# A change to a kernel

A Trainium2 kernel in raw Bass. Each change is traced through the code before it is run; then its result is given, and at the end why.

## The kernel

This version passes the check below. Parts that the changes do not touch are left out, as marked.

~~~python
from contextlib import ExitStack, contextmanager
import concourse.bass as bass
from concourse import mybir
P = 128
W = 512
F32 = mybir.dt.float32
F32R = mybir.dt.float32r
I32 = mybir.dt.int32
ALU = mybir.AluOpType
ACT = mybir.ActivationFunctionType
AX = mybir.AxisListType
B = 8
C = 512
CT = 1024
S = 512
INNER0 = 1024
INNER = 512
KV = 128
LAYERS = 3
PROJ = INNER0 + LAYERS * KV
KT = S // P
QT = S // P
CK = C // P
EPS = 1e-5
SUPPRESS = 20.0
DMA = 16
SHIFT = 96
BIAS = 64
def as_f32(ap):
    return ap.bitcast(F32)
def project_context(nc, name, ctx_t, weights, scratch, is_k):
    KC = CT // P
    VP = 3
    WB = PROJ // P if is_k else KT * VP
    NCH = KC // 2
    RAW = 4
    CHUNK_AT = {2 * j + 1: j for j in range(NCH)}
    with ExitStack() as mem:
        def sb(n, shape, dt):
            return mem.enter_context(nc.sbuf_tensor(f"{name}_{n}", shape, dt))
        def sem(n):
            return mem.enter_context(nc.semaphore(f"{name}_{n}"))
# ... lines 43 to 48 left out
        ps = mem.enter_context(nc.psum_tensor(f"{name}_ps", [P, 2, W], F32))
# ... lines 50 to 58 left out
        def chunk_view(j):
            return raw[:, j % RAW, 0:2 * S].rearrange("p (k s) -> p k s", k=2)
        def width(n):
            return W if is_k or n % VP < 2 else LAYERS * KV
        def raw_count(b, j):
            return b * (DMA * NCH // RAW) + DMA * (KC // RAW + j // RAW + 1)
        block = mem.enter_context(nc.Block())
        @block.gpsimd
        def _(pool):
            for credit in (taken, *stored):
                pool.sem_inc(credit, 1)
        @block.sync
        def _(sp):
            def load(b, place, j):
                sp.wait_ge(lo_done, place * NCH + KC + j + 1 - RAW)
                src = ctx_t[b].rearrange("(k p) s -> p k s", p=P)
                sp.dma_start(chunk_view(j), src[:, 2 * j:2 * j + 2, :]).then_inc(raw_in[j % RAW], DMA)
# ... lines 76 to 81 left out
            with sp.Fori(0, B // 2) as bb:
                for par in range(2):
                    b = bb * 2 + par
                    for n in range(WB):
# ... lines 86 to 92 left out
                        src = out[m % 2][:, :, 0:width(n)]
                        sp.dma_start(dst, as_f32(src) if is_k else src).then_inc(stored[m % 2], DMA)
                        if n in CHUNK_AT:
                            load((b + 1) % B, b + 1, CHUNK_AT[n])
# ... lines 97 to 99 left out
        def _(act):
            def round_chunk(place, par, j):
                act.wait_ge(raw_in[j % RAW], raw_count(place, j))
                act.activation(c_hi[par][:, 2 * j:2 * j + 2, :], chunk_view(j), ACT.Copy).then_inc(hi_done, 1)
            for k in range(KC):
                act.wait_ge(raw_in[k % RAW], DMA * (k // RAW + 1))
                act.activation(w_hi[:, k, :], raw[:, k % RAW, :], ACT.Copy).then_inc(hi_done, 1)
            for j in range(NCH):
                round_chunk(0, 0, j)
            with act.Fori(0, B // 2) as bb:
                for par in range(2):
                    b = bb * 2 + par
                    for n in range(WB):
# ... lines 113 to 115 left out
                        act.wait_ge(stored[m % 2], 1 + bb * (DMA * WB) + DMA * (m // 2))
                        act.activation(out[m % 2][:, 0, 0:w], ps[:, m % 2, 0:w], ACT.Copy).then_inc(out_hi, 1)
                        if n in CHUNK_AT:
                            round_chunk(b + 1, 1 - par, CHUNK_AT[n])
        @block.vector
        def _(dve):
            def rest_chunk(place, par, j):
                dve.wait_ge(hi_done, place * NCH + KC + j + 1)
                dve.tensor_tensor(c_lo[par][:, 2 * j:2 * j + 2, :], chunk_view(j),
                                  as_f32(c_hi[par][:, 2 * j:2 * j + 2, :]), ALU.subtract).then_inc(lo_done, 1)
            for k in range(KC):
                dve.wait_ge(hi_done, k + 1)
# ... lines 128 to 167 left out
    def __init__(self, layers, inner, head, shared_kv):
        self.layers = layers
        self.d = head
        self.T = inner // P
        self.H = P // head
        self.shared = shared_kv
        self.PASS = 4 * head // P
        self.NS = self.H // 2 * KT
        self.M = self.H * QT
        self.KHEADS = 1 if shared_kv else self.H
        assert self.M == 2 * self.NS and self.T % RING == 0
RING = 4
AHEAD = 3
def attention_layers(nc, name, kind, x_in, x_out, k_scratch, v_scratch, wq, wo, norm_w=None, bias=None):
    L, d, T, H, NS, M, PASS = kind.layers, kind.d, kind.T, kind.H, kind.NS, kind.M, kind.PASS
    N = L * B
    has_norm = norm_w is not None
    scale = d ** -0.5
    UT = T // RING
    PRE = (KT - 1, KT - 2) if has_norm else (KT,)
    SUMS = sum(PRE) - len(PRE)
    LATE = 1 if has_norm else 0
    XAT = (M - 1,) if has_norm else (3, M - 1)
    OUT_AT = (2, 3, 5, NS - 1) if has_norm else (1, 2, 3)
    PARTS, EARLY = 4, (3 if has_norm else 2)
    SPLIT_AT = T - AHEAD
    XT = CK if has_norm else CK // 2
    XC = CK // XT
    SQ = CK
    MS = 1 + PARTS
    EARLIER = 1 if has_norm else 0
    LOAD_AT = 2 if has_norm else 0
    RS = 4 if kind.shared else 1
    RES = 4 if kind.shared else 2
    UR = CK // RES
    with ExitStack() as mem:
        def sb(n, shape, dt):
            return mem.enter_context(nc.sbuf_tensor(f"{name}_{n}", shape, dt))
        def sem(n):
            return mem.enter_context(nc.semaphore(f"{name}_{n}"))
# ... lines 208 to 212 left out
        x_lo = sb("x_lo", [P, CK, S], F32R)
        x_raw = sb("x_raw", [P, XT, S], F32)
        x_res = sb("x_res", [P, RS, S], F32) if has_norm else x_raw[:, 1:2, :]
        qn_hi = sb("qn_hi", [P, S], F32R)
        qn_lo = sb("qn_lo", [P, S], F32R)
        a_hi = sb("a_hi", [P, T, S], F32R)
        a_lo = sb("a_lo", [P, T, S], F32R)
        q_ops = sb("q_ops", [P, RING, H, PASS, S], F32R)
        k_ops = sb("k_ops", [P, RING, kind.KHEADS, PASS, S], F32R)
        v = sb("v", [P, KT, P], F32)
        probs = sb("probs", [P, NS, 2, S], F32)
        sums = sb("sums", [P, H // 2, 2, S], F32) if has_norm else probs[:, 0:H // 2]
        stage = sb("stage", [P, 2, S], F32)
        results = sb("results", [P, RES, S], F32) if has_norm else stage
        max_cols = sb("max_cols", [P, P + QT], F32)
        ident = sb("ident", [P, P], F32)
        ones = sb("ones", [P, P if has_norm else d], F32)
        if has_norm:
            w_raw = sb("w_raw", [P, 1, 4 * W], F32)
            qf = sb("qf", [P, S], F32)
            inv = sb("inv", [P, S], F32)
            sq = sb("sq", [P, CK, S], F32)
            ms = sb("ms", [P, 2, S], F32)
            nw = sb("nw", [P, CK], F32)
        else:
            w_raw = probs[:, 0:4].rearrange("p (a b) c s -> p a (b c s)", a=2)
            bo_cols = sb("bo_cols", [P, C // P], F32)
            spare = probs[:, 0:4].rearrange("p a c s -> p (a c) s")
            hit = spare[0:1, 0:4, :]
            mrow, brow = spare[0:2, 4, :], spare[0:2, 5, :]
            key_no, key_no_i = spare[0:1, 6, :], spare[0:1, 7, :].bitcast(I32)
# ... lines 244 to 247 left out
        ps = mem.enter_context(nc.psum_tensor(f"{name}_ps", [P, 8, W], F32))
        OUTB, DENB = 6, 7
        TURNB, QB = 4, 5
        MAXB = (4, 5, 4, 5, 7, 4, 5, 7, 4, 5, 7, 4, 5, 4, 5, 4) if has_norm else (4, 5, 4, 5, 7, 4, 5, 4)
        SUMB = MAXB[(NS + 1) % M]
        OB = (4, 5, 2, 3)
# ... lines 254 to 265 left out
        x_split = sem("x_split")
        sq_step = sem("sq_step")
        ssum_done = sem("ssum_done")
        ms_step = sem("ms_step")
        inv_done = sem("inv_done")
        q_proj = sem("q_proj")
        q_taken = sem("q_taken")
        q_hi = sem("q_hi")
        q_lo = sem("q_lo")
        q_in = [sem(f"q_in{i}") for i in range(RING)]
        k_in = [sem(f"k_in{i}") for i in range(RING)]
        v_in = sem("v_in")
        smax = sem("smax")
        reduced = sem("reduced")
        turned = sem("turned")
        shifted = sem("shifted")
        scored = sem("scored")
        exped = sem("exped")
        pv = sem("pv")
        summed = sem("summed")
        den_done = sem("den_done")
        recip_done = sem("recip_done")
        normed = sem("normed")
        o_hi = sem("o_hi")
        o_lo = sem("o_lo")
        o_proj = sem("o_proj")
        res_in = [sem(f"res_in{i}") for i in range(RS)]
        added = sem("added")
        stored = [sem(f"stored{i}") for i in range(RES)]
        def bank(i):
            return ps[:, i, :]
        def last_use(n):
            return max(m for m in range(n) if MAXB[m] == MAXB[n])
        def k_head(h):
            return 0 if kind.shared else h
        def rows(p):
            return SHIFT if p == PASS - 1 else P
        def place(it, t):
            return (it + 1, t - T) if t >= T else (it, t)
        def ring_count(it, t):
            return it * UT + t // RING + 1
        WCH = 2 * T * P * CK // (4 * W)
        HALF = WCH // 2
        def chunk(w, c):
            src = w.rearrange("(k p) n -> p k n", p=P)
            n = src.shape[1] // HALF
            return src[:, (c % HALF) * n:(c % HALF + 1) * n, :]
        def raw_chunk(c, slot):
            n = (CK if c < HALF else T) // HALF
            return w_raw[:, slot, :].rearrange("p (k n) -> p k n", k=n), range((c % HALF) * n, (c % HALF + 1) * n)
        block = mem.enter_context(nc.Block())
        X0 = P - d
        @block.sync
        def _(sp):
            def load_k(it, t, n=None):
                s = t % RING
                b, l = (0, 0) if n is None else (n % B, n // B)
                for i, part in enumerate((0, 1, 0)):
                    at = (i * d) % P
                    dst = as_f32(k_ops[at:at + d, s, :, (i * d) // P, :])
                    if kind.shared:
                        src = k_scratch[b, INNER0 // P + l, part][t * d:(t + 1) * d, :]
                        src = src.rearrange("(h p) s -> p h s", h=1)
                    else:
                        src = k_scratch[b, t, part].rearrange("(h p) s -> p h s", h=H)
                    sp.dma_start(dst, src).then_inc(k_in[s], DMA)
            def load_q(it, t):
                s = t % RING
                sp.wait_ge(q_lo, it * T + t + 1)
                for h in range(H):
                    for i, part in enumerate((qn_hi, qn_hi, qn_lo)):
                        at = (i * d) % P
                        sp.dma_start(as_f32(q_ops[at:at + d, s, h, (i * d) // P, :]),
                                     as_f32(part[h * d:(h + 1) * d, :])).then_inc(q_in[s], DMA)
            def load_v(t, n=None):
                b, l = (0, 0) if n is None else (n % B, n // B)
                src = v_scratch[b].rearrange("k p n -> p k n")
                if kind.shared:
                    sp.dma_start(v[:, :, :], src[:, :, bass.ds(INNER0 + l * KV, KV)]).then_inc(v_in, DMA)
                else:
                    sp.dma_start(v[:, :, :], src[:, :, t * P:(t + 1) * P]).then_inc(v_in, DMA)
            def load_x(b, c):
                src = x_in[b].rearrange("(k p) s -> p k s", p=P)[:, c * XT:(c + 1) * XT, :]
                sp.dma_start(x_raw[:, :, :], src).then_inc(x_in_s, DMA)
            load_x(0, 0)
            if has_norm:
                sp.dma_start(nw[:, :], norm_w[0]).then_inc(nw_in, DMA)
                sp.dma_start(w_raw[:, 0, :].rearrange("p (k n) -> p k n", k=CK), chunk(wq[0], 0)).then_inc(w_in[0], DMA)
            else:
                sp.dma_start(bo_cols[:, :], bias["bo"]).then_inc(rows_in, DMA)
                for i, m in enumerate(("mask_a", "mask_b")):
                    sp.dma_start(spare[i:i + 1, 4, :], bias[m].rearrange("(a s) -> a s", a=1)).then_inc(rows_in, DMA)
                for i, m in enumerate(("tok_a", "tok_b")):
                    sp.dma_start(tok_i[:, 2 * i:2 * i + 2], bias[m].rearrange("(a s) -> a s", a=1))\
                        .then_inc(rows_in, DMA)
                for t in range(AHEAD):
                    load_k(0, t)
                sp.wait_ge(bias_rows, 6)
# ... lines 364 to 366 left out
                def spread(row):
                    n = row.shape[0]
                    return as_f32(row).rearrange("r (a s) -> r a s", a=1).broadcast_to((n, RING * H, S))
                q_rows = as_f32(q_ops[:, :, :, PASS - 1, :]).rearrange("p s h n -> p (s h) n")
                k_rows = as_f32(k_ops[:, :, :, PASS - 1, :]).rearrange("p s h n -> p (s h) n")
                sp.dma_start(q_rows[BIAS:BIAS + 2], spread(b_hi)).then_inc(rows_set, DMA)
                sp.dma_start(q_rows[BIAS + 2:BIAS + 4], spread(b_lo)).then_inc(rows_set, DMA)
# ... lines 374 to 381 left out
                        load_x(0, c - 1)
                    dst, ks = raw_chunk(c, c % 2)
                    sp.dma_start(dst, chunk((wq if c < HALF else wo)[0], c)).then_inc(w_in[c % 2], DMA)
            if has_norm:
                for t in range(AHEAD):
                    load_k(0, t)
            load_v(0)
            if has_norm:
                sp.wait_ge(x_split, 1)
                sp.wait_ge(sq_step, 1)
                load_x(1, 0)
                sp.wait_ge(w_split, 1)
                sp.dma_start(w_raw[:, 0, :].rearrange("p (k n) -> p k n", k=T), chunk(wo[0], 1))\
                    .then_inc(w_in[0], DMA)
            for t in range(AHEAD):
                load_q(0, t)
            with sp.Fori(0, N) as it:
                nxt = (it + 1) % N
                for t in range(T):
                    sp.wait_ge(scored, 1 + (it * T + t) * NS)
                    it_q, t_q = place(it, t + AHEAD)
                    load_k(it_q, t_q, it if t + AHEAD < T else nxt)
                    if t == LOAD_AT:
                        sp.wait_ge(x_split, (it + 1 + EARLIER) * XC)
                        for i in range(RES):
                            sp.wait_ge(stored[i], 1 + it * (UR * DMA))
                        load_x((it + 1 + EARLIER) % B, 0)
                    if t == 0 and has_norm:
                        with sp.If(it % B == B - 1):
                            sp.wait_ge(w_split, 2 * (it // B) + 2)
                            sp.dma_start(w_raw[:, 0, :].rearrange("p (k n) -> p k n", k=CK),
                                         chunk(wq[nxt // B], 0)).then_inc(w_in[0], DMA)
                            sp.dma_start(nw[:, :], norm_w[nxt // B]).then_inc(nw_in, DMA)
                    if t == LOAD_AT and has_norm:
                        with sp.If(it % B == B - 1):
                            sp.wait_ge(w_split, 2 * (it // B) + 3)
                            sp.dma_start(w_raw[:, 0, :].rearrange("p (k n) -> p k n", k=T),
                                         chunk(wo[nxt // B], 1)).then_inc(w_in[0], DMA)
                    if t == SPLIT_AT:
                        for c in range(1, XC):
                            sp.wait_ge(x_split, (it + 1) * XC + c)
                            load_x(nxt % B, c)
                    if t == T - 1:
                        src = x_in[it % B]
                        sp.wait_ge(added, CK + it * CK)
                        if not has_norm:
                            sp.wait_ge(x_split, (it + 2) * XC)
                        for o in range(RS):
                            sp.dma_start(x_res[:, o, :], src[o * P:(o + 1) * P, :]).then_inc(res_in[o], DMA)
                    if not kind.shared:
                        sp.wait_ge(pv, 1 + (it * T + t + 1) * KT)
                        load_v((t + 1) % T, it if t + 1 < T else nxt)
                    if t < T - 1:
                        load_q(it_q, t_q)
                if kind.shared:
                    sp.wait_ge(pv, 1 + (it + 1) * (T * KT))
                    load_v(0, nxt)
                for o in range(CK):
                    sp.wait_ge(added, CK + it * CK + o + 1)
                    sp.dma_start(x_out[it % B][o * P:(o + 1) * P, :], results[:, o % RES, :])\
                        .then_inc(stored[o % RES], DMA)
                    if o + RS < CK:
                        sp.dma_start(x_res[:, (o + RS) % RS, :],
                                     x_in[it % B][(o + RS) * P:(o + RS + 1) * P, :])\
                            .then_inc(res_in[(o + RS) % RS], DMA)
                load_q(it + 1, AHEAD - 1)
            for i in range(RES):
                sp.wait_ge(stored[i], 1 + N * UR * DMA)
            sp.wait_ge(x_in_s, (N + 1 + EARLIER) * XC * DMA)
            if has_norm:
                sp.wait_ge(w_in[0], (2 * L + 2) * DMA)
                sp.wait_ge(nw_in, (L + 1) * DMA)
            for t in range(AHEAD):
                sp.wait_ge(k_in[t], ring_count(N, t) * (3 * DMA))
                sp.wait_ge(q_in[t], ring_count(N, t) * (3 * H * DMA))
            sp.wait_ge(v_in, (N + 1 if kind.shared else N * T + 1) * DMA)
        @block.gpsimd
        def _(pool):
            for credit in (scored, pv, normed, *stored):
                pool.sem_inc(credit, 1)
            pool.sem_inc(added, CK)
            pool.memset(ident[:, :], 0.0).then_inc(consts, 1)
            pool.wait_ge(consts, 1)
            pool.affine_select(out=ident[:, :], in_=ident[:, :], compare_op=ALU.not_equal, fill=1.0, base=0,
                               pattern=[[-1, P]], channel_multiplier=1).then_inc(consts, 1)
            if not has_norm:
                pool.iota(key_no_i, pattern=[[1, S]], base=0, channel_multiplier=0).then_inc(consts, 1)
                pool.wait_ge(consts, 3)
                pool.memset(as_f32(k_ops[X0:SHIFT, :, :, PASS - 1, :]), 0.0).then_inc(consts, 1)
            def sum_squares(n):
                for k in range(1, CK):
                    pool.wait_ge(sq_step, n * SQ + k)
                    pool.tensor_tensor(sq[:, 0, :], sq[:, 0, :], sq[:, k, :], ALU.add).then_inc(sq_step, 1)
            def sum_probs(it, t):
                for i in range(1, max(PRE)):
                    for hp in (hp for hp in range(H // 2) if i < PRE[hp]):
                        n = i * (H // 2) + hp
                        if n == H // 2 and not has_norm:
                            pool.wait_ge(pv, 1 + (it * T + t) * KT + 1)
                        if i > 1:
                            pool.wait_ge(summed, (it * T + t) * SUMS + n - H + 1)
                        pool.wait_ge(exped, (it * T + t) * NS + n + 1)
                        pool.tensor_tensor(sums[:, hp], (probs if i == 1 else sums)[:, hp], probs[:, n], ALU.add)\
                            .then_inc(summed, 1)
            def rest_q(it, t):
                if has_norm:
                    pool.wait_ge(q_hi, it * T + t + 1)
                    pool.tensor_tensor(qn_lo[:, :], qf[:, :], as_f32(qn_hi[:, :]), ALU.subtract).then_inc(q_lo, 1)
            def rest_output(it, t):
                pool.wait_ge(o_hi, it * T + t + 1)
                pool.tensor_tensor(a_lo[:, t, :], stage[:, t % 2, :], as_f32(a_hi[:, t, :]), ALU.subtract)\
                    .then_inc(o_lo, 1)
            if has_norm:
# ... lines 495 to 499 left out
            with pool.Fori(0, N) as it:
                for t in range(T):
# ... lines 502 to 506 left out
                    if has_norm and t == T - 1:
                        sum_squares(it + 2)
                    rest_q(*place(it, t + AHEAD))
        @block.scalar
        def _(act):
            def round_chunk(c, slot, count, l=0):
                act.wait_ge(w_in[slot], count * DMA)
                raw, ks = raw_chunk(c, slot)
                if c < HALF and has_norm:
                    act.wait_ge(nw_in, (l + 1) * DMA)
                for i, k in enumerate(ks):
                    if c < HALF and has_norm:
                        ins = act.activation(wq_hi[:, k, :], raw[:, i, :], ACT.Copy, scale=nw[:, k:k + 1])
                    else:
                        ins = act.activation((wq_hi if c < HALF else wo_hi)[:, k, :], raw[:, i, :], ACT.Copy)
                ins.then_inc(w_rounded, 1)
            def round_x(n, c):
                act.wait_ge(x_in_s, (n * XC + c + 1) * DMA)
                act.activation(x_hi[:, c * XT:(c + 1) * XT, :], x_raw[:, :, :], ACT.Copy).then_inc(x_hi_done, 1)
            def squares(n):
                act.wait_ge(x_in_s, (n + 1) * DMA)
                act.activation(sq[:, :, :], x_raw[:, :, :], ACT.Square).then_inc(sq_step, 1)
            def inv_rms(n):
                act.wait_ge(ms_step, MS * (n + 1))
                act.activation(inv[:, :], ms[:, 1, :], ACT.Sqrt, scale=scale * scale).then_inc(inv_done, 1)
            def round_q(it, t, first=False):
                if has_norm:
                    act.wait_ge(q_taken, it * T + t + 1)
                else:
                    act.wait_ge(q_proj, it * T + t + 1)
                if not first:
                    it_p, t_p = (it, t - 1) if t > 0 else (it - 1, T - 1)
                    act.wait_ge(q_in[t_p % RING], ring_count(it_p, t_p) * (3 * H * DMA))
                if has_norm:
                    act.activation(qn_hi[:, :], qf[:, :], ACT.Copy).then_inc(q_hi, 1)
                else:
                    act.activation(qn_hi[:, :], bank(QB), ACT.Copy, scale=scale).then_inc(q_hi, 1)
            def shift(it, t):
                act.wait_ge(turned, it * T + t + 1)
                for h in range(H):
                    ins = act.activation(q_ops[SHIFT:SHIFT + 1, t % RING, h, PASS - 1, :],
                                         ps[32 * h:32 * h + 1, TURNB, :], ACT.Copy)
                ins.then_inc(shifted, 1)
            def round_output(it, t):
                act.wait_ge(normed, 1 + it * T + t + 1)
                act.activation(a_hi[:, t, :], stage[:, t % 2, :], ACT.Copy).then_inc(o_hi, 1)
            if has_norm:
                round_x(0, 0)
                squares(0)
                round_chunk(0, 0, 1)
                inv_rms(0)
            else:
                for c in range(HALF):
                    round_chunk(c, c % 2, c // 2 + 1)
                    if c < XC:
                        round_x(0, c)
            for t in range(AHEAD - LATE):
                round_q(0, t, first=(t == 0))
                if not has_norm and HALF + t < WCH:
                    round_chunk(HALF + t, (HALF + t) % 2, (HALF + t) // 2 + 1)
            if not has_norm:
                act.wait_ge(w_split, WCH)
            shift(0, 0)
            if has_norm:
                squares(1)
            with act.Fori(0, N) as it:
                for t in range(T):
                    for s in range(NS):
                        act.wait_ge(scored, 1 + (it * T + t) * NS + s + 1)
                        act.activation(probs[:, s], ps[:, 2 * (s % 2):2 * (s % 2) + 2, :], ACT.Exp)\
                            .then_inc(exped, 1)
                        if t == SPLIT_AT and s in ((3,) if has_norm else (1, 3)):
                            round_x(it + 1, 0 if has_norm else s // 2)
                        if has_norm and t == T - 1 and s == NS - 1:
                            squares(it + 2)
                        if has_norm and t == 1 and s == NS - 1:
                            act.wait_ge(q_taken, (it + 1) * T)
                            inv_rms(it + 1)
                        if has_norm and s == 1:
                            round_q(*place(it, t - 1 + AHEAD))
                        if t > 0 and s == NS // 2:
                            round_output(it, t - 1)
# ... lines 589 to 591 left out
                        if has_norm and t == SPLIT_AT and s == NS // 2:
                            with act.If(it % B == B - 1):
                                round_chunk(0, 0, 2 * (it // B) + 3, it // B + 1)
                    shift(*place(it, t + 1))
                    if not has_norm:
                        round_q(*place(it, t + AHEAD))
                    if t == T - 1:
                        round_output(it, t)
            if has_norm:
                round_q(N, AHEAD - 1)
        @block.vector
        def _(dve):
            dve.memset(max_cols[:, :], 0.0).then_inc(consts_v, 1)
            dve.memset(ones[:, :], 1.0).then_inc(consts_v, 1)
            dve.memset(as_f32(q_ops[X0:P, :, :, PASS - 1, :]), 0.0).then_inc(consts_v, 1)
            dve.memset(as_f32(k_ops[SHIFT:P, :, :, PASS - 1, :]), 1.0).then_inc(consts_v, 1)
            if not has_norm:
                dve.wait_ge(rows_in, 5 * DMA)
                dve.wait_ge(consts, 4)
                step = [0]
                def then(ins):
                    step[0] += 1
                    ins.then_inc(brow_step, 1)
                    dve.wait_ge(brow_step, step[0])
                then(dve.tensor_scalar(brow, mrow, -1.0, 1.0, ALU.mult, ALU.add))
                then(dve.tensor_scalar(mrow, brow, -SUPPRESS, None, ALU.mult))
                dve.tensor_copy(b_hi, mrow).then_inc(bias_rows, 1)
                dve.wait_ge(bias_rows, 1)
                dve.tensor_tensor(b_lo, mrow, as_f32(b_hi), ALU.subtract).then_inc(bias_rows, 1)
                then(dve.tensor_copy(tok[:, :], tok_i[:, :]))
                then(dve.tensor_scalar(tok_w[:, :], tok[:, :], 0.0, float(S), ALU.is_lt, ALU.mult))
# ... lines 623 to 631 left out
            def rest_chunk(c, slot, count):
                dve.wait_ge(w_rounded, count)
                raw, ks = raw_chunk(c, slot)
                hi, lo = (wq_hi, wq_lo) if c < HALF else (wo_hi, wo_lo)
                for i, k in enumerate(ks):
                    if c < HALF and has_norm:
                        ins = dve.scalar_tensor_tensor(out=lo[:, k, :], in0=raw[:, i, :], scalar=nw[:, k:k + 1],
                                                       in1=as_f32(hi[:, k, :]), op0=ALU.mult, op1=ALU.subtract)
                    else:
                        ins = dve.tensor_tensor(lo[:, k, :], raw[:, i, :], as_f32(hi[:, k, :]), ALU.subtract)
                ins.then_inc(w_split, 1)
            def mean_square(n):
                dve.wait_ge(ssum_done, n + 1)
                dve.tensor_scalar(ms[:, 0, :], bank(SUMB), 1.0 / C, EPS, ALU.mult, ALU.add).then_inc(ms_step, 1)
            def invert_mean_square(n, i):
                w = S // PARTS
                if i == 0:
                    dve.wait_ge(ms_step, MS * n + 1)
                dve.reciprocal(ms[:, 1, i * w:(i + 1) * w], ms[:, 0, i * w:(i + 1) * w]).then_inc(ms_step, 1)
            def take_q(it, t, first=False):
                if has_norm:
                    dve.wait_ge(q_proj, it * T + t + 1)
                    if not first:
                        dve.wait_ge(q_lo, it * T + t)
                    dve.wait_ge(inv_done, it + 1)
                    dve.tensor_tensor(qf[:, :], bank(QB), inv[:, :], ALU.mult).then_inc(q_taken, 1)
                else:
                    dve.wait_ge(q_hi, it * T + t + 1)
                    dve.scalar_tensor_tensor(out=qn_lo[:, :], in0=bank(QB), scalar=scale, in1=as_f32(qn_hi[:, :]),
                                             op0=ALU.mult, op1=ALU.subtract).then_inc(q_lo, 1)
            def reduce_max(it, t, n):
                dve.wait_ge(smax, (it * T + t) * M + n + 1)
                col = n % QT + 32 * (n // QT)
                dve.tensor_reduce(max_cols[:, col:col + 1], bank(MAXB[n]),
                                  AX.X, ALU.max, negate=True).then_inc(reduced, 1)
            def split_x(n, c):
                dve.wait_ge(x_hi_done, n * XC + c + 1)
                dve.tensor_tensor(x_lo[:, c * XT:(c + 1) * XT, :], x_raw[:, :, :],
                                  as_f32(x_hi[:, c * XT:(c + 1) * XT, :]), ALU.subtract).then_inc(x_split, 1)
            def reciprocals(it, t, parts):
                n = S // PARTS
                for i in parts:
                    if i == 0:
                        dve.wait_ge(den_done, it * T + t + 1)
                        if not has_norm and t < 2:
                            dve.wait_ge(stored[t], 1 + it * (2 * DMA))
                        if t >= 2:
                            dve.wait_ge(o_lo, it * T + t - 1)
                    dve.reciprocal(stage[:, t % 2, i * n:(i + 1) * n], bank(DENB)[:, i * n:(i + 1) * n])\
                        .then_inc(recip_done, 1)
            def normalise(it, t):
                dve.wait_ge(recip_done, (it * T + t + 1) * PARTS)
                dve.tensor_tensor(stage[:, t % 2, :], bank(OUTB), stage[:, t % 2, :], ALU.mult).then_inc(normed, 1)
            if has_norm:
                split_x(0, 0)
# ... lines 687 to 701 left out
            with dve.Fori(0, N) as it:
# ... lines 703 to 736 left out
                for o in range(CK):
# ... lines 738 to 742 left out
                    else:
                        ins = dve.scalar_tensor_tensor(out=results[:, o % RES, :], in0=bank(OB[o]),
                                                       scalar=bo_cols[:, o:o + 1], in1=x_res[:, o % RS, :],
                                                       op0=ALU.add, op1=ALU.add)
                    ins.then_inc(added, 1)
        @block.tensor
        def _(pe):
            bank_q = q_taken if has_norm else q_lo
            def sum_squares(n):
                pe.wait_ge(sq_step, (n + 1) * SQ)
                pe.matmul(bank(SUMB), ones[:, :], sq[:, 0, :], start=True, stop=True).then_inc(ssum_done, 1)
            def project_q(it, t, tiles=range(CK), first=False):
                if t == 0 and 0 in tiles:
                    pe.wait_ge(x_split, (it + 1) * XC)
                if t == 0 and 0 in tiles and has_norm:
                    pe.wait_ge(ms_step, MS * it + 1)
                    if not first:
                        pe.wait_ge(w_split, 2 * (it // B) + 1)
                for k in tiles:
                    for i, (w, x) in enumerate(((wq_hi, x_hi), (wq_hi, x_lo), (wq_lo, x_hi))):
                        last = pe.matmul(bank(QB), w[:, k, t * P:(t + 1) * P], x[:, k, :],
                                         start=(k == 0 and i == 0), stop=(k == CK - 1 and i == 2))
                if CK - 1 in tiles:
                    last.then_inc(q_proj, 1)
            def maxima(it, t, n):
                s = t % RING
                if n == 0:
                    pe.wait_ge(k_in[s], ring_count(it, t) * (3 * DMA))
                    pe.wait_ge(q_in[s], ring_count(it, t) * (3 * H * DMA))
                elif MAXB[n] in MAXB[:n]:
                    pe.wait_ge(reduced, (it * T + t) * M + last_use(n) + 1)
                h, q = n // QT, n % QT
                for p in range(PASS):
                    last = pe.matmul(bank(MAXB[n]), q_ops[0:rows(p), s, h, p, q * P:(q + 1) * P],
                                     k_ops[0:rows(p), s, k_head(h), p, :], start=(p == 0), stop=(p == PASS - 1))
                last.then_inc(smax, 1)
            def turn(it, t):
                pe.wait_ge(reduced, (it * T + t + 1) * M)
                for q in range(QT):
                    last = pe.transpose(ps[:, TURNB, q * P:(q + 1) * P], max_cols[:, q:q + P], ident[:, :])
                last.then_inc(turned, 1)
            def scores(it, t, n):
                s, kt, hp = t % RING, n // (H // 2), n % (H // 2)
                if n == 0:
                    pe.wait_ge(shifted, it * T + t + 1)
                if n >= 2:
                    pe.wait_ge(exped, (it * T + t) * NS + n - 1)
                for j in range(2):
                    h = 2 * hp + j
                    for p in range(PASS):
                        last = pe.matmul(bank(2 * (n % 2) + j), k_ops[:, s, k_head(h), p, kt * P:(kt + 1) * P],
                                         q_ops[:, s, h, p, :], start=(p == 0), stop=(p == PASS - 1))
                last.then_inc(scored, 1)
            def outputs(it, t, kt):
                if kt == 0:
                    if kind.shared:
                        if t == 0:
                            pe.wait_ge(v_in, (it + 1) * DMA)
                    else:
                        pe.wait_ge(v_in, (it * T + t + 1) * DMA)
                    pe.wait_ge(normed, 1 + it * T + t)
                pe.wait_ge(exped, (it * T + t) * NS + (kt + 1) * (H // 2))
                for h in range(H):
                    c0 = (t if kind.shared else h) * d
                    last = pe.matmul(ps[h * d:(h + 1) * d, OUTB, :], v[:, kt, c0:c0 + d],
                                     probs[:, kt * (H // 2) + h // 2, h % 2, :],
                                     start=(kt == 0), stop=(kt == KT - 1), skip_group_check=True)
                last.then_inc(pv, 1)
            def denominators(it, t):
                pe.wait_ge(summed, (it * T + t + 1) * SUMS)
                for kt in (0, *range(min(PRE), KT)):
                    for h in (h for h in range(H) if kt == 0 or kt >= PRE[h // 2]):
                        rhs = probs[:, kt * (H // 2) + h // 2, h % 2, :] if kt else sums[:, h // 2, h % 2, :]
                        last = pe.matmul(ps[h * d:(h + 1) * d, DENB, :], ones[:, 0:d], rhs, start=(kt == 0),
                                         stop=(kt == KT - 1 or PRE[h // 2] == KT), skip_group_check=True)
                last.then_inc(den_done, 1)
            def project_out(o, tiles):
                for t in tiles:
                    for i, (w, a) in enumerate(((wo_hi, a_hi), (wo_hi, a_lo), (wo_lo, a_hi))):
                        last = pe.matmul(bank(OB[o]), w[:, t, o * P:(o + 1) * P], a[:, t, :],
                                         start=(t == 0 and i == 0), stop=(t == T - 1 and i == 2))
                if T - 1 in tiles:
                    last.then_inc(o_proj, 1)
# ... lines 826 to 837 left out
            for n in range(M):
                if n == 1:
                    pe.wait_ge(bank_q, AHEAD)
                maxima(0, 0, n)
            turn(0, 0)
            with pe.Fori(0, N) as it:
                for t in range(T):
# ... lines 845 to 850 left out
                    for r in range(NS):
                        if has_norm and r == NS - 1:
                            outputs(it, t, KT - 1)
                        if MAXB.index(DENB) in (2 * r, 2 * r + 1):
                            pe.wait_ge(normed, 1 + it * T + t)
                        maxima(*place(it, t + 1), 2 * r)
                        summing = has_norm and t == 0 and r == NS // 2
                        if summing:
                            pe.wait_ge(reduced, (it * T + t + 1) * M + last_use(2 * r + 1) + 1)
                            sum_squares(it + 1)
                        if t == 0 and r == 0 and H == 2:
                            pe.wait_ge(added, CK + it * CK)
                        if H // 2 + r < NS and not (r == 0 and has_norm):
                            scores(it, t, H // 2 + r)
                        if r == 0:
                            pe.wait_ge(bank_q, it * T + t + AHEAD)
                        if not summing:
                            maxima(*place(it, t + 1), 2 * r + 1)
                        if r == 0 and has_norm:
                            scores(it, t, H // 2)
                        if r in OUT_AT and not (r == NS - 1 and has_norm):
                            outputs(it, t, OUT_AT.index(r))
                        if summing:
                            pe.wait_ge(ms_step, MS * (it + 1) + 1)
                            maxima(*place(it, t + 1), 2 * r + 1)
                    if not has_norm:
                        outputs(it, t, KT - 1)
                    else:
                        denominators(it, t)
                    turn(*place(it, t + 1))
                    if has_norm:
                        project_q(*place(it, t + AHEAD))
                    else:
                        project_q(*place(it, t + AHEAD), tiles=range(CK - 1))
                        denominators(it, t)
                        project_q(*place(it, t + AHEAD), tiles=range(CK - 1, CK))
                pe.wait_ge(w_split, WCH * (it // B + 1))
                pe.wait_ge(o_lo, (it + 1) * T - 1)
                pe.wait_ge(shifted, (it + 1) * T + 1)
                project_out(0, range(T - 1))
                pe.wait_ge(bank_q, (it + 1) * T + AHEAD)
                project_out(1, range(T - 1))
                pe.wait_ge(o_lo, (it + 1) * T)
                project_out(0, [T - 1])
                project_out(1, [T - 1])
                pe.wait_ge(exped, (it + 1) * (T * NS))
                for o in range(2, CK):
                    project_out(o, range(T))
def build(nc, a, out):
    k_scratch = nc.dram_tensor("k_scratch", (B, PROJ // P, 2, P, S), F32, kind="Internal").ap()
    v_scratch = nc.dram_tensor("v_scratch", (B, KT, P, PROJ), F32, kind="Internal").ap()
    project_context(nc, "kp", a["ctx_t"], a["wk"], k_scratch, True)
    project_context(nc, "vp", a["ctx_t"], a["wv"], v_scratch, False)
    bias = dict(bo=a["bo"], mask_a=a["mask_a"], mask_b=a["mask_b"], tok_a=a["tok_a"], tok_b=a["tok_b"])
    attention_layers(nc, "a0", Kind(1, INNER0, 64, False), a["x_t"], out, k_scratch, v_scratch,
                     a["wq0"], a["wo0"], bias=bias)
    attention_layers(nc, "a1", Kind(LAYERS, INNER, 32, True), out, out, k_scratch, v_scratch,
                     a["wq"], a["wo"], norm_w=a["norm_w"])
def kernel(**inputs):
    import numpy as np
    import concourse.bacc as bacc
    from concourse.bass_utils import run_bass_kernel_spmd
    own = range(1, LAYERS + 1)
    arrays = {
        "x_t": inputs["x"].transpose(0, 2, 1),
        "ctx_t": inputs["ctx_2048"].transpose(0, 2, 1),
        "wk": np.concatenate([inputs["L0_xattn_Wk"]] + [inputs[f"L{i}_xattn_wk"] for i in own], axis=1),
        "wv": np.concatenate([inputs["L0_xattn_Wv"]] + [inputs[f"L{i}_xattn_wv"] for i in own], axis=1),
        "wq0": inputs["L0_xattn_Wq"][None],
        "wo0": inputs["L0_xattn_Wo"][None],
        "wq": np.stack([inputs[f"L{i}_xattn_wq"] for i in own]),
        "wo": np.stack([inputs[f"L{i}_xattn_wo"] for i in own]),
        "norm_w": np.stack([inputs[f"L{i}_xattn_norm_w"].reshape(CK, P).T for i in own]),
        "bo": inputs["L0_xattn_bo"].reshape(CK, P).T,
        "mask_a": inputs["mask_S_fk1"],
        "mask_b": inputs["mask_S_fk0"],
        "tok_a": inputs["L0_xattn_token_indices_A"],
        "tok_b": inputs["L0_xattn_token_indices_B"],
    }
    arrays = {n: np.ascontiguousarray(x) for n, x in arrays.items()}
    nc = bacc.Bacc("TRN2", target_bir_lowering=False, num_devices=1)
    aps = {n: nc.dram_tensor(f"in_{n}", x.shape, mybir.dt.from_np(x.dtype), kind="ExternalInput").ap()
           for n, x in arrays.items()}
    out = nc.dram_tensor("out_t", (B, C, S), F32, kind="ExternalOutput").ap()
    build(nc, aps, out)
    r = run_bass_kernel_spmd(nc, [{f"in_{n}": x for n, x in arrays.items()}], core_ids=[0])
    return np.ascontiguousarray(r.results[0]["out_t"].transpose(0, 2, 1))
~~~

## The check

Each version is built for the chip and then run in the instruction-level simulator with its race detector on. The run must end, and the outputs must be finite and agree with the reference within bounds. A version can fail by a data race, a semaphore race, a deadlock, NaN or inf, wrong values, a read of memory that it has not written, or a refusal by the build. The simulator fills memory that was never written with NaN and refuses most reads of bytes that still belong to an earlier tile.

## Change 1, to the kernel above

~~~diff
--- before.py
+++ after.py
@@ -225,6 +225,7 @@
         stage = sb("stage", [P, 2, S], F32)
         results = sb("results", [P, RES, S], F32) if has_norm else stage
         max_cols = sb("max_cols", [P, P + QT], F32)
+        max_rows = sb("max_rows", [P, 2, S], F32R)
         ident = sb("ident", [P, P], F32)
         ones = sb("ones", [P, P if has_norm else d], F32)
         if has_norm:
@@ -278,7 +279,8 @@
         smax = sem("smax")
         reduced = sem("reduced")
         turned = sem("turned")
-        shifted = sem("shifted")
+        rounded_max = sem("rounded_max")
+        shifted = [sem(f"shifted{i}") for i in range(2)]
         scored = sem("scored")
         exped = sem("exped")
         pv = sem("pv")
@@ -313,6 +315,10 @@
         def raw_chunk(c, slot):
             n = (CK if c < HALF else T) // HALF
             return w_raw[:, slot, :].rearrange("p (k n) -> p k n", k=n), range((c % HALF) * n, (c % HALF + 1) * n)
+        SIN = H * DMA
+        UR_T = T // 2
+        def shift_count(it, t):
+            return it * UR_T + t // 2 + 1
         block = mem.enter_context(nc.Block())
         X0 = P - d
         @block.sync
@@ -337,6 +343,11 @@
                         at = (i * d) % P
                         sp.dma_start(as_f32(q_ops[at:at + d, s, h, (i * d) // P, :]),
                                      as_f32(part[h * d:(h + 1) * d, :])).then_inc(q_in[s], DMA)
+            def load_shift(it, t):
+                sp.wait_ge(rounded_max, it * T + t + 1)
+                for h in range(H):
+                    sp.dma_start(as_f32(q_ops[SHIFT:SHIFT + 1, t % RING, h, PASS - 1, :]),
+                                 as_f32(max_rows[32 * h:32 * h + 1, t % 2, :])).then_inc(shifted[t % 2], DMA)
             def load_v(t, n=None):
                 b, l = (0, 0) if n is None else (n % B, n // B)
                 src = v_scratch[b].rearrange("k p n -> p k n")
@@ -394,7 +405,11 @@
                 sp.dma_start(w_raw[:, 0, :].rearrange("p (k n) -> p k n", k=T), chunk(wo[0], 1))\
                     .then_inc(w_in[0], DMA)
             for t in range(AHEAD):
+                if t == AHEAD - LATE:
+                    load_shift(0, 0)
                 load_q(0, t)
+            if not LATE:
+                load_shift(0, 0)
             with sp.Fori(0, N) as it:
                 nxt = (it + 1) % N
                 for t in range(T):
@@ -428,6 +443,7 @@
                             sp.wait_ge(x_split, (it + 2) * XC)
                         for o in range(RS):
                             sp.dma_start(x_res[:, o, :], src[o * P:(o + 1) * P, :]).then_inc(res_in[o], DMA)
+                    load_shift(*place(it, t + 1))
                     if not kind.shared:
                         sp.wait_ge(pv, 1 + (it * T + t + 1) * KT)
                         load_v((t + 1) % T, it if t + 1 < T else nxt)
@@ -448,6 +464,8 @@
             for i in range(RES):
                 sp.wait_ge(stored[i], 1 + N * UR * DMA)
             sp.wait_ge(x_in_s, (N + 1 + EARLIER) * XC * DMA)
+            sp.wait_ge(shifted[0], (N * UR_T + 1) * SIN)
+            sp.wait_ge(shifted[1], N * UR_T * SIN)
             if has_norm:
                 sp.wait_ge(w_in[0], (2 * L + 2) * DMA)
                 sp.wait_ge(nw_in, (L + 1) * DMA)
@@ -541,12 +559,11 @@
                     act.activation(qn_hi[:, :], qf[:, :], ACT.Copy).then_inc(q_hi, 1)
                 else:
                     act.activation(qn_hi[:, :], bank(QB), ACT.Copy, scale=scale).then_inc(q_hi, 1)
-            def shift(it, t):
+            def shift(it, t, first=False):
                 act.wait_ge(turned, it * T + t + 1)
-                for h in range(H):
-                    ins = act.activation(q_ops[SHIFT:SHIFT + 1, t % RING, h, PASS - 1, :],
-                                         ps[32 * h:32 * h + 1, TURNB, :], ACT.Copy)
-                ins.then_inc(shifted, 1)
+                if not first:
+                    act.wait_ge(shifted[t % 2], (shift_count(it, t) - 1) * SIN)
+                act.activation(max_rows[:, t % 2, :], bank(TURNB), ACT.Copy).then_inc(rounded_max, 1)
             def round_output(it, t):
                 act.wait_ge(normed, 1 + it * T + t + 1)
                 act.activation(a_hi[:, t, :], stage[:, t % 2, :], ACT.Copy).then_inc(o_hi, 1)
@@ -566,7 +583,7 @@
                     round_chunk(HALF + t, (HALF + t) % 2, (HALF + t) // 2 + 1)
             if not has_norm:
                 act.wait_ge(w_split, WCH)
-            shift(0, 0)
+            shift(0, 0, first=True)
             if has_norm:
                 squares(1)
             with act.Fori(0, N) as it:
@@ -784,7 +801,7 @@
             def scores(it, t, n):
                 s, kt, hp = t % RING, n // (H // 2), n % (H // 2)
                 if n == 0:
-                    pe.wait_ge(shifted, it * T + t + 1)
+                    pe.wait_ge(shifted[t % 2], shift_count(it, t) * SIN)
                 if n >= 2:
                     pe.wait_ge(exped, (it * T + t) * NS + n - 1)
                 for j in range(2):
@@ -886,7 +903,7 @@
                         project_q(*place(it, t + AHEAD), tiles=range(CK - 1, CK))
                 pe.wait_ge(w_split, WCH * (it // B + 1))
                 pe.wait_ge(o_lo, (it + 1) * T - 1)
-                pe.wait_ge(shifted, (it + 1) * T + 1)
+                pe.wait_ge(rounded_max, (it + 1) * T + 1)
                 project_out(0, range(T - 1))
                 pe.wait_ge(bank_q, (it + 1) * T + AHEAD)
                 project_out(1, range(T - 1))
@@ -928,7 +945,7 @@
         "tok_b": inputs["L0_xattn_token_indices_B"],
     }
     arrays = {n: np.ascontiguousarray(x) for n, x in arrays.items()}
-    nc = bacc.Bacc("TRN2", target_bir_lowering=False, num_devices=1)
+    nc = bacc.Bacc("TRN2", target_bir_lowering=False, num_devices=1, dynamic_dma_scratch_size=1024)
     aps = {n: nc.dram_tensor(f"in_{n}", x.shape, mybir.dt.from_np(x.dtype), kind="ExternalInput").ap()
            for n, x in arrays.items()}
     out = nc.dram_tensor("out_t", (B, C, S), F32, kind="ExternalOutput").ap()
~~~

### Trace

1. The hunks, in order.
 - New SBUF `max_rows` [P,2,S] F32R.
 - Semaphore `shifted` becomes two, and `rounded_max` is new.
 - New `SIN = H*DMA`, `UR_T = T//2` and `shift_count`.
 - SP gains `load_shift`, a DMA from `max_rows` row 32h into row 96 of `q_ops`.
 - `load_shift` is called in the prologue and in each loop trip before `load_v`/`load_q`.
 - SP gains two final waits.
 - ACT `shift` copies the whole of PSUM bank 4 into `max_rows`; its prologue call has `first=True`.
 - PE `scores` waits on `shifted[t % 2]`; the wait before `project_out(0)` moves to `rounded_max`.
 - `dynamic_dma_scratch_size=1024` is passed to Bacc.

2. Space. `max_rows` takes 2*512*4 = 4096 bytes per partition. Is the total close? For a0, from printed shapes and natural shapes for the hidden x_hi and weights: x 16 KiB, weights 64, x_raw 4, qn 4, a 32, q_ops 32, k_ops 32, v 2, probs 16, stage 4, making 206 KiB. Then max_cols 528, ident 512, ones 256 and bo_cols 16 bytes bring it to 212256 bytes, and `max_rows` to 216352. That exceeds the roughly 208 KiB (212992) that the Trainium skill's SBUF page leaves after a 16 KiB descriptor carveout. With a 1 KiB carveout, 223 KiB (228352) remain. For a1 the same sum gives about 208 KiB. Both fit if the argument sets the carveout. Does anything still need the ring? It serves SWDGE only, and every printed DMA is `sp.dma_start`, hence HWDGE; printed Pool code holds only compute and `sem_inc`.

3. Are the new operands legal and defined? `act.activation(max_rows[:, t % 2, :], bank(TURNB), ACT.Copy)` reads 128 partitions by 512 fp32 of one bank. `turn` makes four transposes with `max_cols[:, q:q + P]` as input, and each writes all 128 partitions of 128 columns, so the bank is full. `max_cols` is set by `dve.memset(max_cols[:, :], 0.0)`, so unused columns are finite. `reduce_max` puts head h at column q + 32h, so row 32h of the turned result is head h. The DMA copies `max_rows[32*h:32*h+1]` to partition 96: [1,512] on both sides, dtype F32 by bitcast on both. Values were already rounded to F32R by the copy.

4. Row 96: who else touches it? For d=64, PASS=2, and `load_q` writes pass 1 rows 0 to 63; bias rows are 64 to 67; the memset covers 64 to 127. For d=32, `load_q` writes rows 0 to 95. `maxima` uses `rows(p)` = 96 on the last pass. Only the memset and `scores` meet row 96. The chain DVE memset, `reduced`, PE `turn`, `turned`, ACT, `rounded_max`, SP orders the memset. An older `scores` reading the same ring slot (t-4) precedes `turn` on PE, where matmuls complete in program order by the skill's TensorE page, so `turned` covers it.

5. Counts. a0: T=8, H=2, SIN=32, UR_T=4. a1: T=4, H=4, SIN=64, UR_T=2. For a1, (0,0) needs `shifted[0]` 64, (0,1) `shifted[1]` 64, (0,2) `shifted[0]` 128, and (1,0) `shifted[0]` (2+0+1)*64 = 192. By then even loads are (0,0), (0,2), (1,0): three. Last: `shifted[0]` ends at (24*2+1)*64 and `shifted[1]` at 24*2*64, matching the final waits. The a0 ends are 33*32 and 32*32, also matching.

6. Can increments of a later load meet an earlier wait? H DMAs share a semaphore, but each wait asks for the full sum. The load of t+2 needs `rounded_max` t+2, which ACT gives only after `act.wait_ge(shifted[t % 2], (shift_count(it, t) - 1) * SIN)`, so the previous group has landed. PE passed its own wait in `scores(t, 0)` before `turn(t+2)`. That ACT wait also protects the `max_rows` slot from being overwritten under a DMA. For (0,1) the count is 0, and slot 1 has no earlier reader.

7. Bank 4 after the copy. The next PE writer is `maxima(t+1, 0)`, or `project_out(0)` at the end of a trip. `scores(t, 0)` waits for the DMA, which followed `rounded_max`, which is later than the read. The call that places `scores` 0 to H//2-1 falls in the left-out 845 to 850; the printed calls begin at H//2, and the change does not touch them. For `project_out(0)`, `rounded_max >= (it+1)*T+1` names exactly the copy for (it+1, 0).

8. SP blocks in order: does `load_shift(t+1)` sit ahead of something needed to produce it? It needs `turn(t+1)` at the end of PE trip t. That uses k and q of t+1, loaded ahead, v for t, loaded in SP trip t-1, and shift t, also issued in trip t-1. The following `load_v` waits for `pv` of trip t, which comes before that turn.

9. Is `load_q` after it a trap? a0: ACT does `shift(t+1)` and then `round_q(t+3)`, whose `q_in` wait concerns t+2, issued in SP trip t-1. a1: `load_q(t+3)` needs `q_lo`, from `round_q(t+3)` in ACT trip t+1 at s=1, which needs scores of t+1 and so shift t+1. SP issues that shift first, so no cycle forms. At T-1, `load_shift(it+1, 0)` precedes the stores and `load_q(it+1, 2)`.

10. Prologue. a1: `load_q` 0 and 1, `load_shift(0,0)`, then `load_q(0,2)`; ACT rounds only q 0 and 1 before `shift(0,0)`, and q 2 in the first trip after scores. a0: three `load_q` and then the shift, matching three `round_q` calls before ACT's shift. Both orders agree.

11. SP's conditional waits ahead of `load_shift`. At t=2 in a1, `w_split` 2*(it//B)+3 and `x_split` it+2 are the counts that `project_q(it+1, 0)` already needs at the end of PE trip 1, so neither needs shift 3. In a0 at t=5, `x_split` follows from `round_x` at s=1, with scores of trip 5 released by trip 4's load. At t=T-1, `x_split` (it+2)*XC is met by `project_q(it+1, 0)` at the end of PE trip 5. `added` there concerns the previous trip.

12. Weighing. The riskiest new access is the DMA write of row 96 while PE may still read that ring slot; `sp.wait_ge(rounded_max, it * T + t + 1)` closes it through `turned`. The remaining doubt is the builder's handling of the small scratch, which the Trainium skill does not describe. The forecast is a pass.

Verdict before the run: it passes the check (chance of passing: 88 in 100).

### Result

The version passed the check. It also gave the right result on a Trainium2 chip.

## Why change 1 passed

A near version deadlocked:

~~~text
DeadlockException: Deadlock detected!
simulate(): machine quiescent with 15 timeline(s) still parked — deadlock:
  Core 0: ACT waits for PE, PE waits for SP, SP waits for PL, PL waits for ACT.
  The program has branches, so an instruction said to be still to come may never run.
  Core 0: ACT is stuck at I-5869 (Activation, kernel.py:590): a1_scored (Sem210) is 1 and must be >= 2. PE I-6703 (Matmult, kernel.py:807) would add 1, but comes 1 instruction after I-6702, where PE is stuck; 31 more instructions would add to it.
  Cor
~~~

From that version to this one:

~~~diff
--- before.py
+++ after.py
@@ -406,6 +406,9 @@
                     .then_inc(w_in[0], DMA)
             for t in range(AHEAD):
+                if t == AHEAD - LATE:
+                    load_shift(0, 0)
                 load_q(0, t)
-            load_shift(0, 0)
+            if not LATE:
+                load_shift(0, 0)
             with sp.Fori(0, N) as it:
                 nxt = (it + 1) % N
~~~

The place where this change could most easily break is the prologue order on the sync queue. In the normed call `LATE = 1`, so ACT rounds only q tiles 0 and 1 before `shift(0, 0, first=True)`. Tile 2 comes from `round_q(*place(it, t - 1 + AHEAD))` at `s == 1` of the first loop trip, after ACT has waited for `scored` twice. The lines `if t == AHEAD - LATE:` and `load_shift(0, 0)` put the shift DMA before `load_q(0, 2)`.

The near version issued all three `load_q` calls first. `load_q(0, 2)` waits for `q_lo` to reach 3; Pool supplies that only after `q_hi` reaches 3. ACT never gets there: `a1_scored (Sem210) is 1 and must be >= 2`, its wait at s=0, where the 1 is the credit. PE likely stands at `pe.wait_ge(shifted[t % 2], shift_count(it, t) * SIN)`, which needs the DMA behind SP's blocked wait. This is the message's ring of ACT, PE, SP and PL.

The deciding rule comes from the code and is confirmed by the message: a queue that waits in order must issue a transfer before any wait whose fulfilment depends on it. In the un-normed call `LATE` is 0 and all three tiles are rounded before the shift, so `if not LATE:` may put it last.

The trace in hindsight. The forecast was right. Step 10 decided it: it set ACT's two rounded tiles against SP's order, which is exactly where the near version fails. Step 8 is false for the normed call in "v for t, loaded in SP trip t-1": there `load_v` runs once per `it`, under `if kind.shared:` after the t loop; the conclusion stands. The other counts recompute: 212256 and 216352 bytes, final values 49*64 and 48*64 for a1, 33*32 and 32*32 for a0. The pass settles the doubt of step 12 about the small scratch for this build, and the chip run gave right results with it. Step 2 assumes the shapes of `x_hi` and the weights, whose lines are left out; step 7 leaves the placing of the first scores to left-out lines too.

To carry over. When a direct engine write is replaced by a DMA on a queue that issues in order, check in the prologue as well as in the loop that no earlier wait on that queue needs a result which itself depends on the new transfer. Do this for every variant of the kernel, since a constant such as `LATE` can change which order is safe.
